# Setup of the cross-attention bias selector moved from the Pool engine to the Vector engine, with its own clearing semaphore

A Trainium2 kernel in raw Bass, reviewed for correctness before it was run.

## The reference

~~~python
import numpy as np
import jax
import jax.numpy as jnp
def _softmax(x, axis=-1):
    return jax.nn.softmax(x, axis=axis)
def _gelu(x):
    return jax.nn.gelu(x, approximate=True)
def _silu(x):
    return jax.nn.silu(x)
def _sigmoid(x):
    return jax.nn.sigmoid(x)
def _layernorm(x, axis=-1, eps=1e-05):
    m = jnp.mean(x, axis=axis, keepdims=True)
    v = jnp.var(x, axis=axis, keepdims=True)
    return (x - m) / jnp.sqrt(v + eps)
def _scatter_add(tgt, idx, src, axis=0):
    return tgt.at[idx].add(src)
def _segment_sum(src, seg, n):
    return jax.ops.segment_sum(src, seg, n)
kernel_name = 'mk_decoder_postln_d1_seqx_r4_ecc4c3'
def setup_inputs(seed: int=0):
    np.random.seed(seed)
    _w = jnp.asarray
    def _rec_inputs():
        import jax
        import jax.numpy as jnp
        _rk = jax.random.key(seed)
        x = -0.0003929 + 0.9999 * jax.random.normal(jax.random.fold_in(_rk, 1), (32, 256, 256), jnp.float32)
        _lenS = 256 - jax.random.randint(jax.random.fold_in(_rk, 7), (32,), 0, max(1, 256 // 4) + 1, jnp.int32)
        _lenS2 = 120 - jax.random.randint(jax.random.fold_in(_rk, 8), (32,), 0, max(1, 120 // 4) + 1, jnp.int32)
        _ctx_1024P = jax.random.normal(jax.random.fold_in(_rk, 11), (32, 16, 256), jnp.float32)
        _ctx_1024c = jax.random.dirichlet(jax.random.fold_in(_rk, 511), 0.3 * jnp.ones((16,), jnp.float32), (32, 120))
        _ctx_1024t = jnp.einsum('bsk,bkd->bsd', _ctx_1024c, _ctx_1024P)
        _ctx_1024t = _ctx_1024t * jax.lax.rsqrt(jnp.mean(jnp.square(_ctx_1024t)) + 1e-12) * 0.953939
        ctx_1024 = 2.81802e-05 + 1.00001 * (_ctx_1024t + 0.3 * jax.random.normal(jax.random.fold_in(_rk, 611), (32, 120, 256), jnp.float32))
        fside_1xSxS2_0 = 0.000675642 + 1.00031 * jax.random.normal(jax.random.fold_in(_rk, 12), (1, 256, 120), jnp.float32)
        return (x, ctx_1024, fside_1xSxS2_0)
    x, ctx_1024, fside_1xSxS2_0 = _rec_inputs()
    def _L0_attn_setup():
        import jax, jax.numpy as jnp
        import numpy as np
        DIM_IN, DIM_K, DIM_V, NH = (256, 256, 256, 16)
        DK, DV = (DIM_K // NH, DIM_V // NH)
        key = jax.random.key(seed)
        kx, kq, kk, kv = jax.random.split(key, 4)
        x = jax.random.normal(kx, (4, 512, DIM_IN), dtype=jnp.float32)
        Wq = jax.random.normal(kq, (DIM_K, DIM_IN), dtype=jnp.float32) / np.sqrt(DIM_IN)
        Wk = jax.random.normal(kk, (DK, DIM_IN), dtype=jnp.float32) / np.sqrt(DIM_IN)
        Wv = jax.random.normal(kv, (DV, DIM_IN), dtype=jnp.float32) / np.sqrt(DIM_IN)
        return {'x': x, 'Wq': Wq, 'Wk': Wk, 'Wv': Wv}
    _L0_attn_all = _L0_attn_setup()
    _L0_attn_in = {k: v for k, v in _L0_attn_all.items() if k in ('Wq', 'Wk', 'Wv')}
    del _L0_attn_all
    def _L0_xattn_setup():
        import jax, jax.numpy as jnp
        import numpy as np
        import math
        D = 256
        B, S = (8, 512)
        def _proj(x, W1, b1, W2, b2):
            h = jnp.einsum('bsd,od->bso', x, W1) + b1
            return jnp.einsum('bsd,od->bso', h, W2) + b2
        key = jax.random.key(seed)
        ks = jax.random.split(key, 8)
        q = jax.random.normal(ks[0], (B, S, D), dtype=jnp.float32)
        k = jax.random.normal(ks[1], (B, S, D), dtype=jnp.float32)
        v1 = jax.random.normal(ks[2], (B, S, D), dtype=jnp.float32)
        mask = jax.random.normal(ks[3], (1, S, S), dtype=jnp.float32)
        lim = 1.0 / math.sqrt(D)
        W1 = jax.random.uniform(ks[4], (D, D), jnp.float32, -lim, lim)
        b1 = jax.random.uniform(ks[5], (D,), jnp.float32, -lim, lim)
        W2 = jax.random.uniform(ks[6], (D, D), jnp.float32, -lim, lim)
        b2 = jax.random.uniform(ks[7], (D,), jnp.float32, -lim, lim)
        return {'q': q, 'k': k, 'v1': v1, 'mask': mask, 'W1': W1, 'b1': b1, 'W2': W2, 'b2': b2}
    _L0_xattn_all = _L0_xattn_setup()
    _L0_xattn_in = {k: v for k, v in _L0_xattn_all.items() if k in ('W1', 'b1', 'W2', 'b2')}
    del _L0_xattn_all
    def _L0_ffn_setup():
        import jax, jax.numpy as jnp
        import numpy as np
        TOP_K = 2
        EPS = 1e-09
        key = jax.random.key(seed)
        ks = jax.random.split(key, 6)
        B, T, D, H, E = (4, 512, 256, 512, 8)
        x = jax.random.normal(ks[0], (B, T, D), dtype=jnp.float32)
        Wg = jax.random.normal(ks[1], (E, D), dtype=jnp.float32) * 0.02
        W1 = jax.random.normal(ks[2], (E, 2 * H, D), dtype=jnp.float32) * 0.02
        b1 = jax.random.normal(ks[3], (E, 2 * H), dtype=jnp.float32) * 0.02
        Wo = jax.random.normal(ks[4], (D, H), dtype=jnp.float32) * 0.02
        bo = jax.random.normal(ks[5], (D,), dtype=jnp.float32) * 0.02
        return {'x': x, 'Wg': Wg, 'W1': W1, 'b1': b1, 'Wo': Wo, 'bo': bo}
    _L0_ffn_all = _L0_ffn_setup()
    _L0_ffn_in = {k: v for k, v in _L0_ffn_all.items() if k in ('Wg', 'W1', 'b1', 'Wo', 'bo')}
    del _L0_ffn_all
    return {'x': x, 'ctx_1024': ctx_1024, 'fside_1xSxS2_0': fside_1xSxS2_0, 'L0_attn_Wq': _L0_attn_in['Wq'], 'L0_attn_Wk': _L0_attn_in['Wk'], 'L0_attn_Wv': _L0_attn_in['Wv'], 'L0_xattn_W1': _L0_xattn_in['W1'], 'L0_xattn_b1': _L0_xattn_in['b1'], 'L0_xattn_W2': _L0_xattn_in['W2'], 'L0_xattn_b2': _L0_xattn_in['b2'], 'L0_ffn_Wg': _L0_ffn_in['Wg'], 'L0_ffn_W1': _L0_ffn_in['W1'], 'L0_ffn_b1': _L0_ffn_in['b1'], 'L0_ffn_Wo': _L0_ffn_in['Wo'], 'L0_ffn_bo': _L0_ffn_in['bo']}
def reference(x, ctx_1024, fside_1xSxS2_0, L0_attn_Wq, L0_attn_Wk, L0_attn_Wv, L0_xattn_W1, L0_xattn_b1, L0_xattn_W2, L0_xattn_b2, L0_ffn_Wg, L0_ffn_W1, L0_ffn_b1, L0_ffn_Wo, L0_ffn_bo):
    import jax
    import jax.numpy as jnp
    def _L0_attn_ref(x, Wq, Wk, Wv):
        import jax, jax.numpy as jnp
        import numpy as np
        DIM_IN, DIM_K, DIM_V, NH = (256, 256, 256, 16)
        DK, DV = (DIM_K // NH, DIM_V // NH)
        B, S, _ = x.shape
        scale = 1.0 / np.sqrt(DK)
        q = (x @ Wq.T).reshape(B, S, NH, DK).transpose(0, 2, 1, 3)
        k = x @ Wk.T
        v = x @ Wv.T
        dist = jnp.einsum('bhqd,bkd->bhqk', q, k) * scale
        dist = jax.nn.softmax(dist, axis=-1)
        att = jnp.einsum('bhqk,bkd->bhqd', dist, v)
        return att.transpose(0, 2, 1, 3).reshape(B, S, DIM_V)
    def _L0_xattn_ref(q, k, v1, mask, W1, b1, W2, b2):
        import jax, jax.numpy as jnp
        import numpy as np
        import math
        D = 256
        B, S = (8, 512)
        def _proj(x, W1, b1, W2, b2):
            h = jnp.einsum('bsd,od->bso', x, W1) + b1
            return jnp.einsum('bsd,od->bso', h, W2) + b2
        qp = _proj(q, W1, b1, W2, b2)
        kp = _proj(k, W1, b1, W2, b2)
        scale = 1.0 / math.sqrt(qp.shape[-1])
        qk = jnp.einsum('bqd,bkd->bqk', qp, kp) * scale
        qk = qk + mask
        attn = jax.nn.softmax(qk, axis=-1)
        return jnp.einsum('bqk,bkd->bqd', attn, v1)
    def _L0_ffn_ref(x, Wg, W1, b1, Wo, bo):
        import jax, jax.numpy as jnp
        import numpy as np
        TOP_K = 2
        EPS = 1e-09
        E = Wg.shape[0]
        gate_logits = jnp.einsum('btd,ed->bte', x, Wg)
        gate_scores = jax.nn.softmax(gate_logits, axis=-1)
        topk_val, topk_idx = jax.lax.top_k(gate_scores, TOP_K)
        topk_val = topk_val / (topk_val.sum(axis=-1, keepdims=True) + EPS)
        comb = (jax.nn.one_hot(topk_idx, E, dtype=x.dtype) * topk_val[..., None]).sum(axis=-2)
        out = jnp.zeros_like(x)
        for e in range(E):
            h = jnp.einsum('btd,hd->bth', x, W1[e]) + b1[e]
            a, b = jnp.split(h, 2, axis=-1)
            g = a * jax.nn.sigmoid(b)
            eo = jnp.einsum('bth,dh->btd', g, Wo) + bo
            out = out + eo * comb[..., e:e + 1]
        return out
    x = _layernorm(x + _L0_attn_ref(x, L0_attn_Wq, L0_attn_Wk, L0_attn_Wv), axis=-1)
    x = _layernorm(x + _L0_xattn_ref(x, ctx_1024, ctx_1024, fside_1xSxS2_0, L0_xattn_W1, L0_xattn_b1, L0_xattn_W2, L0_xattn_b2), axis=-1)
    x = _layernorm(x + _L0_ffn_ref(x, L0_ffn_Wg, L0_ffn_W1, L0_ffn_b1, L0_ffn_Wo, L0_ffn_bo), axis=-1)
    return x
_drawn_inputs = setup_inputs
def setup_inputs(seed=0):
    import zlib
    import numpy as np
    out = dict(_drawn_inputs(seed))
    spreads = {}
    factors = {'L0_xattn_b1': 28.254, 'L0_xattn_b2': 24.952, 'L0_ffn_b1': 8.0, 'L0_ffn_bo': 2.713}
    for name, (base, spread) in spreads.items():
        noise = np.random.default_rng([zlib.crc32(name.encode()), seed]).standard_normal(out[name].shape)
        drawn = base * np.exp(spread * noise) if base else spread * noise
        out[name] = jnp.asarray(drawn.astype(out[name].dtype))
    for name, factor in factors.items():
        out[name] = (out[name] * factor).astype(out[name].dtype)
    return out
~~~

## The kernel before

This version failed with a data race:

~~~text
RaceCondition: Serialization hazard (Pool instruction with Q7 core 2 writing SBUF partitions 32-47 then Pool instruction with Q7 core 0 writing SBUF partitions 32-47): the earlier instruction is Pool instruction #19 and engine Pool is only synchronized with Pool instructions through #18 when the current instruction issues; two Q7 cores both reading, or both writing, the same 16 SBUF partitions at the same time can corrupt data and hang the Pool engine (seen on trn2 hardware). Make the Pool engine wait for the earlier instruction's completion before it issues the current one.
Earlier instruction:
I-480 :  PL Memset wait:S[pool_chain]>=2 out=[dt.float32@vaug_set+16:[[256, 128], [32, 8]]] mode=Const constant=1065353216 
Current instruction:
I-482 :  PL Memset out=[dt.bfloat16@bias_pick_set+4096:[[128, 1], [1, 128]]] mode=Const constant=16256 
~~~

Parts that the change does not touch are left out, as marked.

~~~python
from contextlib import ExitStack
import numpy as np
import concourse.bass as bass
from concourse import mybir
F32 = mybir.dt.float32
BF16 = mybir.dt.bfloat16
F32R = mybir.dt.float32r
U32 = mybir.dt.uint32
ALU = mybir.AluOpType
ACT = mybir.ActivationFunctionType
AX = mybir.AxisListType
P = 128
EPS = 1e-5
GATE_EPS = 1e-9
QPART = (0, 1, 0, 1, 0, 2)
KROWS = 96
VROWS = 16
MROWS = 3
class Step:
    def __init__(self, j, r):
        self.j, self.r = j, r
    def back(self, k):
# ... lines 23 to 38 left out
def attention(nc, ctx, io, dram):
    B, S, D = io["x"].shape
    SC = io["context"].shape[1]
    NH = 16
    DK = D // NH
    DC = D // P
    QC = S // P
    E = io["wg_t"].shape[1]
    UNITS = 16
    SELF_SCALE = DK ** -0.5
    CROSS_SCALE = D ** -0.5
    GROUP = 4 * SC
    NGROUP = B // 4
    STRIDE = dram["stride"]
    def sb(name, shape, dt=F32):
        return ctx.enter_context(nc.sbuf_tensor(name, shape, dt))
    def ps(name, shape, dt=F32):
        return ctx.enter_context(nc.psum_tensor(name, shape, dt))
    def sem(name):
        return ctx.enter_context(nc.semaphore(name))
    qstack = sb("qstack", [P, 4, NH, S], BF16)
    with (nc.sbuf_tensor("w1", [P, DC, D], F32) as w1, nc.sbuf_tensor("w2t", [P, DC, D], F32) as w2t,
          nc.sbuf_tensor("wc", [P, DC, D], F32) as wc, nc.sbuf_tensor("gram", [P, DC, D], F32) as gram,
          nc.sbuf_tensor("ctx_t", [P, DC, 2, GROUP], F32) as ctx_t):
        pass
    PT = 8
# ... lines 65 to 79 left out
    mask = sb("mask", [P, QC, SC])
    bias_pick = sb("bias_pick", [KROWS, P], BF16)
    iota_e = sb("iota_e", [P, QC, E])
    b1c = sb("b1c", [P, DC])
# ... lines 84 to 86 left out
    uvec_all = sb("uvec_all", [P, DC, KROWS])
    cvec_all = sb("cvec_all", [P, DC, KROWS])
    c_dot_c = sb("c_dot_c", [KROWS, 1])
    keymap = sb("keymap", [P, DC, B * SC])
    keybias = sb("keybias", [KROWS, B * SC], BF16)
    bias_full = sb("bias_full", [KROWS, 2, GROUP])
    bias_rest = sb("bias_rest", [KROWS, GROUP])
    vt = sb("vt", [KROWS + VROWS, 2, S])
    ksmall = sb("ksmall", [P, 2, S], BF16)
    vaug = sb("vaug", [P, 4, QC, 32])
    negmax = sb("negmax", [P, 2, NH, QC])
    mrest = sb("mrest", [P, 2, NH, QC])
    mpart = sb("mpart", [P, 2, MROWS, NH, QC], BF16)
    mrows = sb("mrows", [MROWS * NH * QC, 2, P], BF16)
    att_t = sb("att_t", [P, 2, 2 * S])
    rden = sb("rden", [P, 2, QC * 8])
    att = sb("att", [P, 2, QC, D])
    xres = sb("xres", [P, 2, QC, D])
    y1 = sb("y1", [P, 2, QC, D])
    stats1 = sb("stats1", [P, 2, QC, 6])
    mv1 = sb("mv1", [P, 2, QC, 2])
    vare1 = sb("vare1", [P, 2, QC])
    nmean1 = sb("nmean1", [P, 2, QC])
    rstd1 = sb("rstd1", [P, 2, QC])
    shift1 = sb("shift1", [P, 2, QC])
    x1 = sb("x1", [P, 2, QC, D])
    x1t = sb("x1t", [P, 2, DC, S])
    cscore = sb("cscore", [P, 2, QC, SC])
    cnegmax = sb("cnegmax", [P, 2, QC])
    cprob = sb("cprob", [P, 2, QC, SC])
    csum = sb("csum", [P, 2, QC])
    crec = sb("crec", [P, 2, QC])
    cprob_t = sb("cprob_t", [SC, 2, S])
    ctxv = sb("ctxv", [SC, 2, D])
    y2 = sb("y2", [P, 2, QC, D])
    stats2 = sb("stats2", [P, 2, QC, 6])
    mv2 = sb("mv2", [P, 2, QC, 2])
    vare2 = sb("vare2", [P, 2, QC])
    nmean2 = sb("nmean2", [P, 2, QC])
    rstd2 = sb("rstd2", [P, 2, QC])
    shift2 = sb("shift2", [P, 2, QC])
    ROW = D + E + 1
    x2 = sb("x2", [P, 2, QC, ROW])
    x2t = sb("x2t", [P, 2, DC, S])
    logits = sb("logits", [P, 2, QC, E])
    top = sb("top", [P, 2, QC, 8])
    topi = sb("topi", [P, 2, QC, 8], U32)
    topf = sb("topf", [P, 2, QC, 2])
    gneg = sb("gneg", [P, 2, QC])
    gexp = sb("gexp", [P, 2, QC, E])
    gsum = sb("gsum", [P, 2, QC])
    gtop = sb("gtop", [P, 2, QC, 2])
    gden = sb("gden", [P, 2, QC])
    hot = sb("hot", [P, 2, QC, 2, E])
    hotsum = sb("hotsum", [P, 2, QC, E], BF16)
    before = sb("before", [P, P], BF16)
    all_ones = sb("all_ones", [P, P], BF16)
    place = sb("place", [P, 2, QC, E])
    chosen = sb("chosen", [P, 2, QC, 2, E])
    slotf = sb("slotf", [P, 2, QC, 2])
    slots = sb("slots", [P, 2, QC * 2], U32)
    base = dram["base"]
    psS = ps("psS", [P, 2, 512])
    psT = ps("psT", [P, 2, 512])
    psO = ps("psO", [P, 2, 512])
    psA = ps("psA", [P, 512])
    psB = ps("psB", [P, 512])
    names = [
        "projections_loaded", "setup_loaded", "ctx_group_even", "ctx_group_odd", "consts_made", "wc_product", "c_product", "wc_copied", "gram_product",
        "gram_copied", "keymap_product", "keymap_copied", "keybias_split", "bias_link", "vectors_spread",
        "xt_loaded0", "xt_loaded1", "xres_loaded0", "xres_loaded1", "ctxv_loaded0", "ctxv_loaded1",
        "q_stored", "q_stacked0", "q_stacked1", "m_stacked0", "m_stacked1", "x2_stored0", "x2_stored1",
        "dispatched0", "dispatched1",
        "q_projected", "kv_projected", "v_transposed", "max_scored", "m_transposed", "scored", "pv_done", "att_transposed",
        "x1_transposed", "cross_scored", "cprob_transposed", "cross_out", "x2_transposed", "gate_scored", "counted",
        "q1_cast", "kv_cast", "v_copied", "k_mid", "m_copied", "exp_done", "att_copied", "x1t_copied", "cross_exp",
        "cprobt_copied", "x2t_copied", "gate_exp",
        "q_rest", "k_rest", "k_split", "max_reduced", "m_split", "att_normed", "var1_ready", "x1_ready",
        "cross_masked", "y2_ready", "var2_ready", "x2_ready", "gate_max", "hot_ready", "comb_ready", "slots_ready", "slot_link", "stats1_ready",
        "stats2_ready", "den_ready", "m_link", "gate_link", "score_link", "crec_ready",
        "q_split", "y1_ready", "rstd1_ready", "rstd2_ready", "pool_chain",
    ]
    sm = {n: sem(n) for n in names}
    def wait(eng, name, value):
        if isinstance(value, int) and value <= 0:
            return
        eng.wait_ge(sm[name], value)
    def done(b, per=1, k=None):
        k = per if k is None else k
        return per * b.n + k
    def active(b):
        return not b.fixed or 0 <= b.n < B
    def clamp(b):
        return Step(0, B - 1) if b.fixed and b.n >= B else b
    def pipeline(eng, step):
        for r in range(8):
            step(Step(0, r))
        with eng.Fori(2, B // 4) as j:
            for r in range(4):
                step(Step(j, r))
        for r in range(7):
            step(Step(B // 4, r))
    def load_context_group(eng, g):
        name = "ctx_group_odd" if g % 2 else "ctx_group_even"
        eng.dma_start(ctx_t[:, :, g % 2, :],
                      io["context_t"][:, g * GROUP:(g + 1) * GROUP].rearrange("(c p) k -> p c k", p=P)
                      ).then_inc(sm[name], 16)
    def context_group(t, u):
        places = [(0, UNITS)] * 2 + [(n, k) for n in (1, 2) for k in (3, 8, 13)]
        return [g for g in range(NGROUP) if t.fixed and (t.n, u) == places[g]]
    block = ctx.enter_context(nc.Block())
    @block.sync
    def _(sp):
        sp.dma_start(wq[:, :, :], io["wq_t"].rearrange("(c p) o -> p c o", p=P)
                     ).then_inc(sm["projections_loaded"], 16)
        sp.dma_start(wkv[:, :, KROWS:KROWS + VROWS], io["wv_t"].rearrange("(c p) o -> p c o", p=P)
                     ).then_inc(sm["projections_loaded"], 16)
        for k in range(KROWS // DK):
            sp.dma_start(wkv[:, :, k * DK:(k + 1) * DK],
                         io["wk_t"].rearrange("(c p) o -> p c o", p=P)).then_inc(sm["projections_loaded"], 16)
        def load_setup():
            for dst, src in (
                (w1, io["w1"].rearrange("(c p) o -> p c o", p=P)), (w2t, io["w2_t"].rearrange("(c p) o -> p c o", p=P)),
                (wg, io["wg_t"].rearrange("(c p) o -> p c o", p=P)), (mask, io["mask"].rearrange("(c p) k -> p c k", p=P)),
            ):
                sp.dma_start(dst[:, :, :], src).then_inc(sm["setup_loaded"], 16)
            for dst, src in ((b1c, io["b1"]), (b2c, io["b2"])):
                sp.dma_start(dst[:, :], src).then_inc(sm["setup_loaded"], 16)
            for g in range(2):
                load_context_group(sp, g)
        def load_experts(t):
            H2 = dram["b1"].shape[1] // E
            if t.n == B + 1:
                sp.dma_start(dram["bo"][:, :], io["bo"].unsqueeze(0).to_broadcast([P, D])
                             ).then_inc(dram["biases_loaded"], 16)
                for e in range(E):
                    sp.dma_start(dram["b1"][:, e * H2:(e + 1) * H2], io["f1_b"][e].unsqueeze(0).to_broadcast([P, H2])
                                 ).then_inc(dram["biases_loaded"], 16)
            if t.n == B + 3:
                wait(sp, "pv_done", 4 * B)
                wait(sp, "exp_done", UNITS * B)
                for e in range(E):
                    sp.dma_start(dram["w1_raw"][:, :, e * H2:(e + 1) * H2],
                                 io["f1_t"][e].rearrange("(c p) h -> p c h", p=P)
                                 ).then_inc(dram["w1_loaded"][e], 16)
        def load_xt(b):
            if active(b):
                wait(sp, "kv_projected", done(b.back(2)))
                sp.dma_start(xt[:, b.s2], io["x_t"][bass.ds(b.n, 1)].rearrange("o (c p) s -> p (o c) s", p=P)
                             ).then_inc(sm[f"xt_loaded{b.s2}"], 16)
        def step(t):
            load_xt(t)
            if t.fixed and t.n == 0:
                load_setup()
            b = t.back(6)
            if active(b):
                wait(sp, "x2_ready", done(b))
                rows = dram["sum"][0:B * S, :].rearrange("(b s) d -> b s d", s=S)[bass.ds(b.n, 1)]
                sp.dma_start(rows.rearrange("o (c p) d -> p (o c) d", p=P), x2[:, b.s2, :, 0:D]
                             ).then_inc(sm[f"x2_stored{b.s2}"], 16)
            b = t.back(3)
            if active(b):
                wait(sp, "y1_ready", done(b.back(2)))
                sp.dma_start(xres[:, b.s2], io["x"][bass.ds(b.n, 1)].rearrange("o (c p) d -> p (o c) d", p=P)
                             ).then_inc(sm[f"xres_loaded{b.s2}"], 16)
            b = t.back(4)
            if active(b):
                wait(sp, "cross_out", done(b.back(2)))
                sp.dma_start(ctxv[:, b.s2], io["context"][bass.ds(b.n, 1)].rearrange("o k d -> (o k) d")
                             ).then_inc(sm[f"ctxv_loaded{b.s2}"], 16)
            b = t.back(2)
            if active(b):
                wait(sp, "m_copied", done(b))
                sp.dma_start(qstack[KROWS:KROWS + MROWS, b.s4], mrows[:, b.s2]).then_inc(sm[f"m_stacked{b.s2}"], 16)
            b = t
            if active(b):
                wait(sp, "q1_cast", done(b))
                wait(sp, "q_split", done(b, 2))
                sp.dma_start(dram["q"][b.s2].rearrange("t (c p) s -> p t c s", p=P), qpart[:, b.s2]
                             ).then_inc(sm["q_stored"], 16)
                wait(sp, "q_stored", done(b, 16))
                wait(sp, "scored", done(b.back(4), UNITS))
                for i, part in enumerate(QPART):
                    sp.dma_start(qstack[i * DK:(i + 1) * DK, b.s4],
                                 dram["q"][b.s2, part].rearrange("(h d) s -> d h s", d=DK)
                                 ).then_inc(sm[f"q_stacked{b.s2}"], 16)
            if t.fixed:
                load_experts(t)
        pipeline(sp, step)
        for s in range(2):
            sp.wait_ge(sm[f"x2_stored{s}"], 16 * (B // 2))
    @block.gpsimd
    def _(pool):
        pool.memset(ident[:, :], 0.0).then_inc(sm["pool_chain"], 1)
        pool.memset(neg_half[:, :], -0.5)
        pool.memset(neg_one[:, :], -1.0)
        pool.memset(eps_c[:, :], EPS)
        pool.memset(all_ones[:, :], 1.0)
        pool.memset(before[:, :], 1.0)
        pool.iota(base[:, 0, :], pattern=[[STRIDE, E]], base=0, channel_multiplier=0,
                  allow_small_or_imprecise_dtypes=True)
        for s in range(2):
            pool.iota(x2[:, s, :, D + E], pattern=[[P, QC]], base=s * S, channel_multiplier=1,
                      allow_small_or_imprecise_dtypes=True)
        pool.memset(one_c[:, :], 1.0)
        pool.memset(bias_pick[:, :], 0.0)
        pool.iota(iota_e[:, :, :], pattern=[[0, QC], [1, E]], base=0, channel_multiplier=0,
                  allow_small_or_imprecise_dtypes=True)
        pool.memset(vaug[:, :, :, :], 0.0).then_inc(sm["pool_chain"], 1)
        pool.wait_ge(sm["pool_chain"], 2)
        pool.memset(vaug[:, :, :, DK:DK + 1], 1.0)
        for k in range(3):
            pool.memset(bias_pick[32 * k:32 * k + 1, :], 1.0)
        pool.affine_select(out=ident[:, :], in_=ident[:, :], compare_op=ALU.not_equal, fill=1.0, base=0,
                           pattern=[[-1, P]], channel_multiplier=1).then_inc(sm["pool_chain"], 1)
        pool.wait_ge(sm["pool_chain"], 3)
        pool.affine_select(out=before[:, :], in_=before[:, :], compare_op=ALU.is_gt, fill=0.0, base=0,
                           pattern=[[1, P]], channel_multiplier=-1)
        pool.tensor_copy(ident_b[:, :], ident[:, :]).then_inc(sm["consts_made"], 1)
        def rstd(b, var, mv, vare, nmean, out, shift, ready):
            wait(pool, var, done(b))
            pool.tensor_tensor(vare[:, b.s2], mv[:, b.s2, :, 1], eps_c[:, :], ALU.add)
            pool.tensor_tensor(nmean[:, b.s2], mv[:, b.s2, :, 0], neg_one[:, :], ALU.mult).then_inc(sm[ready], 1)
            wait(pool, ready, 3 * b.n + 1)
            pool.tensor_tensor(out[:, b.s2], vare[:, b.s2], neg_half[:, :], ALU.pow).then_inc(sm[ready], 1)
            wait(pool, ready, 3 * b.n + 2)
            pool.tensor_tensor(shift[:, b.s2], nmean[:, b.s2], out[:, b.s2], ALU.mult).then_inc(sm[ready], 1)
        def step(t):
            b7, b6, b4 = t.back(7), t.back(6), t.back(4)
            if active(b6):
                rstd(b6, "var2_ready", mv2, vare2, nmean2, rstd2, shift2, "rstd2_ready")
            if active(t):
                wait(pool, "q_rest", done(t))
                wait(pool, "q_stored", done(t.back(2), 16))
                pool.tensor_tensor(qpart[:, t.s2, 1], qrest[:, t.s2], one_c[:, :].unsqueeze(2).to_broadcast([P, DC, S]),
                                   ALU.mult).then_inc(sm["q_split"], 1)
                wait(pool, "slots_ready", done(b7))
                wait(pool, "q_split", 2 * t.n + 1)
                pool.tensor_tensor(qpart[:, t.s2, 2], qrest[:, t.s2], qpart[:, t.s2, 1], ALU.subtract
                                   ).then_inc(sm["q_split"], 1)
            if active(b7):
                if not active(t):
                    wait(pool, "slots_ready", done(b7))
                for c in range(QC):
                    for k in range(2):
                        pool.indirect_dma_start(
                            out=dram["lists"], out_offset=bass.IndirectOffsetOnAxis(
                                ap=slots[:, b7.s2, 2 * c + k:2 * c + k + 1], axis=0),
                            in_=x2[:, b7.s2, c, :], in_offset=None).then_inc(sm[f"dispatched{b7.s2}"], 16)
            if active(b4):
                wait(pool, "att_normed", done(b4, 2))
                wait(pool, f"xres_loaded{b4.s2}", 16 * b4.half + 16)
                pool.tensor_tensor(y1[:, b4.s2], att[:, b4.s2], xres[:, b4.s2], ALU.add).then_inc(sm["y1_ready"], 1)
                rstd(b4, "var1_ready", mv1, vare1, nmean1, rstd1, shift1, "rstd1_ready")
        pipeline(pool, step)
        for s in range(2):
            pool.wait_ge(sm[f"dispatched{s}"], 2 * QC * 16 * (B // 2))
    @block.tensor
    def _(pe):
        mm = nc.tensor.matmul
        pe.wait_ge(sm["projections_loaded"], 16 * (2 + KROWS // DK))
        pe.wait_ge(sm["consts_made"], 1)
        def fold_projections():
            pe.wait_ge(sm["setup_loaded"], 16 * 6)
            for oc in range(DC):
                for k in range(DC):
                    last = mm(psO[:, oc, 0:D], w2t[:, k, oc * P:(oc + 1) * P], w1[:, k, :], start=k == 0,
                              stop=k == DC - 1)
            last.then_inc(sm["wc_product"], 1)
            for oc in range(DC):
                for k in range(DC):
                    last = mm(psT[:, 0, oc:oc + 1], w2t[:, k, oc * P:(oc + 1) * P], b1c[:, k:k + 1], start=k == 0,
                              stop=k == DC - 1)
            last.then_inc(sm["c_product"], 1)
            pe.wait_ge(sm["wc_copied"], 2)
            for ic in range(DC):
                for k in range(DC):
                    mm(psO[:, ic, 0:D], wc[:, k, ic * P:(ic + 1) * P], wc[:, k, :], start=k == 0, stop=k == DC - 1)
            for ic in range(DC):
                for k in range(DC):
                    mm(psT[:, 1, ic:ic + 1], wc[:, k, ic * P:(ic + 1) * P], cvec[:, k:k + 1], start=k == 0,
                       stop=k == DC - 1)
            pe.wait_ge(sm["vectors_spread"], 1)
            for k in range(DC):
                last = mm(psA[0:KROWS, 0:1], cvec_all[:, k, :], cvec[:, k:k + 1], start=k == 0, stop=k == DC - 1)
            last.then_inc(sm["gram_product"], 1)
            pe.wait_ge(sm["gram_copied"], 2)
            pe.wait_ge(sm["vectors_spread"], 2)
        def map_contexts(g):
            pe.wait_ge(sm["ctx_group_odd" if g % 2 else "ctx_group_even"], 16 * (g // 2 + 1))
            if g >= 1:
                pe.wait_ge(sm["keymap_copied"], 3 * g)
            for ic in range(DC):
                for k in range(DC):
                    mm(psO[:, ic, 0:GROUP], gram[:, k, ic * P:(ic + 1) * P], ctx_t[:, k, g % 2, :],
                       start=k == 0, stop=k == DC - 1)
            for k in range(DC):
                last = mm(psT[0:KROWS, 0, 0:GROUP], uvec_all[:, k, :], ctx_t[:, k, g % 2, :], start=k == 0,
                          stop=k == DC - 1)
            last.then_inc(sm["keymap_product"], 1)
        bank_a = {"x1_transposed": ("x1t_copied", 5, 1, 1), "cross_scored": ("score_link", 5, 1, 1),
                  "m_transposed": ("m_copied", 2, 1, 1), "att_transposed0": ("att_normed", 4, 2, 1),
# ... lines 389 to 420 left out
        def step(t):
            b1, b2, b3, b4, b5, b6 = (t.back(k) for k in range(1, 7))
            for u in range(UNITS):
# ... lines 424 to 443 left out
                if u == 4 and active(b5):
                    wait(pe, "x1t_copied", done(b5))
                    bank_read(bank_a, t, "cross_scored")
                    for c in range(QC):
                        for k in range(DC):
                            mm(psA[:, c * SC:(c + 1) * SC], x1t[:, b5.s2, k, c * P:(c + 1) * P],
                               keymap[:, k, bass.ds(b5.n * SC, SC)], start=k == 0, stop=False)
                        last = mm(psA[:, c * SC:(c + 1) * SC], bias_pick[:, :], keybias[:, bass.ds(b5.n * SC, SC)],
                                  start=False, stop=True)
                    last.then_inc(sm["cross_scored"], 1)
# ... lines 454 to 543 left out
            if t.fixed and t.n == 2:
                wait(pe, "keymap_copied", 3 * NGROUP)
                wait(pe, "keybias_split", NGROUP)
        pipeline(pe, step)
    @block.scalar
    def _(act):
        copy = nc.scalar.copy
        act.wait_ge(sm["consts_made"], 1)
        def copy_projections():
# ... lines 553 to 557 left out
            for ic in range(DC):
                last = copy(gram[:, ic, :], psO[:, ic, 0:D])
            last.then_inc(sm["gram_copied"], 1)
            act.wait_ge(sm["gram_copied"], 2)
        def copy_keymap(g):
            act.wait_ge(sm["keymap_product"], g + 1)
            for ic in range(DC):
                nc.scalar.activation(keymap[:, ic, g * GROUP:(g + 1) * GROUP], psO[:, ic, 0:GROUP], ACT.Identity,
                                     bias=uvec[:, ic:ic + 1]).then_inc(sm["keymap_copied"], 1)
            if g + 2 < NGROUP:
                load_context_group(act, g + 2)
# ... lines 569 to 595 left out
                    wait(act, "q_stored", done(t.back(2), 16))
                    copy(qpart[:, t.s2, 0].rearrange("p c s -> p (c s)"), psB[:, :]).then_inc(sm["q1_cast"], 1)
                if u == 4 and active(b6):
                    wait(act, f"x2_stored{b6.s2}", 16 * b6.half)
                    wait(act, "x2_transposed", done(b6.back(2)))
                    wait(act, f"dispatched{b6.s2}", 2 * QC * 16 * b6.half)
                    norm(x2, rstd2, shift2, y2, b6, "rstd2_ready", "x2_ready")
                if u == 6 and active(b6):
                    wait(act, "x2_transposed", done(b6))
                    wait(act, "gate_scored", done(b6.back(2)))
                    copy(x2t[:, b6.s2].rearrange("p c s -> p (c s)"), psB[:, :]).then_inc(sm["x2t_copied"], 1)
                if u == 7 and active(b2):
                    wait(act, "m_transposed", done(b2))
                    wait(act, f"m_stacked{b2.s2}", 16 * b2.half)
                    copy(mrows[:, b2.s2], psA[0:MROWS * NH * QC, 0:P // 2].bitcast(BF16)).then_inc(sm["m_copied"], 1)
                if u == 7 and active(b5):
                    wait(act, "cross_masked", done(b5))
                    wait(act, "cprob_transposed", done(b5.back(2)))
                    wait(act, "y2_ready", done(b5.back(2)))
                    for c in range(QC):
                        last = nc.scalar.activation(cprob[:, b5.s2, c, :], cscore[:, b5.s2, c, :], ACT.Exp,
                                                    bias=cnegmax[:, b5.s2, c:c + 1],
                                                    accum_out=csum[:, b5.s2, c:c + 1])
                    last.then_inc(sm["cross_exp"], 1)
                if u == 10 and active(b5):
                    wait(act, "cprob_transposed", done(b5))
                    wait(act, "cross_out", done(b5.back(2)))
                    copy(cprob_t[:, b5.s2], psB[0:SC, 0:S]).then_inc(sm["cprobt_copied"], 1)
                if u == 11 and active(b6):
                    wait(act, "gate_max", done(b6))
                    wait(act, "comb_ready", done(b6.back(2)))
                    for c in range(QC):
                        nc.scalar.activation(gexp[:, b6.s2, c, :], logits[:, b6.s2, c, :], ACT.Exp,
                                             bias=gneg[:, b6.s2, c:c + 1], accum_out=gsum[:, b6.s2, c:c + 1])
                        last = nc.scalar.activation(gtop[:, b6.s2, c, :], top[:, b6.s2, c, 0:2], ACT.Exp,
                                                    bias=gneg[:, b6.s2, c:c + 1])
                    last.then_inc(sm["gate_exp"], 1)
                if u == 12 and active(t):
                    wait(act, "kv_projected", done(t))
                    wait(act, "v_transposed", done(t.back(2)))
                    wait(act, "scored", UNITS * (t.n - 3))
                    copy(vt[KROWS:KROWS + VROWS, t.s2], psB[KROWS:KROWS + VROWS, 0:S]).then_inc(sm["v_copied"], 1)
                    copy(kstack[0:KROWS, t.s4], psB[0:KROWS, 0:S]).then_inc(sm["kv_cast"], 1)
                if u == 13 and active(t):
                    wait(act, "k_rest", done(t))
                    copy(kstack[32:64, t.s4], krest[32:64, t.s2])
                    copy(ksmall[64:80, t.s2], krest[64:80, t.s2]).then_inc(sm["k_mid"], 1)
                if u == 14 and active(t):
                    wait(act, "v_transposed", done(t))
                    wait(act, "pv_done", 4 * (t.n - 3))
                    copy(vaug[:, t.s4, :, 0:DK], psB[:, S:S + QC * DK].rearrange("p (c d) -> p c d", c=QC)
                         ).then_inc(sm["v_copied"], 1)
                if active(b3):
                    wait(act, "scored", UNITS * b3.n + u + 1)
                    if u % 4 == 0:
                        wait(act, "pv_done", 4 * b3.n + u // 4 - 1)
                    nc.scalar.activation(probs[:, u % PT, :], psT[:, u % 2, :], ACT.Exp, scale=SELF_SCALE
                                         ).then_inc(sm["exp_done"], 1)
                    if u == 11:
                        copy_att(b3, 0)
            if t.fixed and t.n == 0:
                copy_projections()
            for g in context_group(t, UNITS):
                copy_keymap(g)
        pipeline(act, step)
    @block.vector
    def _(dve):
        v = nc.vector
        v.memset(kstack[KROWS:KROWS + MROWS], 1.0)
        dve.wait_ge(sm["consts_made"], 1)
        def copy_vectors():
            dve.wait_ge(sm["setup_loaded"], 16 * 6)
            dve.wait_ge(sm["c_product"], 1)
            v.tensor_tensor(cvec[:, :], psT[:, 0, 0:DC], b2c[:, :], ALU.add).then_inc(sm["wc_copied"], 1)
            dve.wait_ge(sm["wc_copied"], 2)
            v.tensor_copy(cvec_all[:, :, :], cvec[:, :].unsqueeze(2).to_broadcast([P, DC, KROWS])
                          ).then_inc(sm["vectors_spread"], 1)
            dve.wait_ge(sm["gram_product"], 1)
            v.tensor_copy(uvec[:, :], psT[:, 1, 0:DC])
            v.tensor_copy(c_dot_c[:, :], psA[0:KROWS, 0:1]).then_inc(sm["gram_copied"], 1)
            dve.wait_ge(sm["gram_copied"], 2)
            v.tensor_copy(uvec_all[:, :, :], uvec[:, :].unsqueeze(2).to_broadcast([P, DC, KROWS])
                          ).then_inc(sm["vectors_spread"], 1)
        def copy_keybias(g):
            part = keybias[:, g * GROUP:(g + 1) * GROUP]
            full = bias_full[:, g % 2, :]
            dve.wait_ge(sm["keymap_product"], g + 1)
            v.tensor_scalar(full, psT[0:KROWS, 0, 0:GROUP], c_dot_c[:, :], None, ALU.add
                            ).then_inc(sm["keymap_copied"], 1)
            dve.wait_ge(sm["keymap_copied"], 3 * g + 1)
            v.tensor_copy(part, full).then_inc(sm["bias_link"], 1)
            dve.wait_ge(sm["bias_link"], 3 * g + 1)
            for low, high in ((32, 64), (64, 96)):
                last = v.tensor_tensor(bias_rest[low:high], full[low:high], part[low:high], ALU.subtract)
            last.then_inc(sm["bias_link"], 1)
            dve.wait_ge(sm["bias_link"], 3 * g + 2)
            for low, high in ((32, 64), (64, 96)):
                last = v.tensor_copy(part[low:high], bias_rest[low:high])
            last.then_inc(sm["bias_link"], 1)
            dve.wait_ge(sm["bias_link"], 3 * g + 3)
            v.tensor_tensor(part[64:96], bias_rest[64:96], part[64:96], ALU.subtract).then_inc(sm["keybias_split"], 1)
        def stats(y, out, b, name):
            for c in range(QC):
                last = v.bn_stats(out[:, b.s2, c, :], y[:, b.s2, c, :])
            last.then_inc(sm[name], 1)
        def moments(out, mv, b, name):
            for c in range(QC):
                last = v.bn_aggr(mv[:, b.s2, c, :], out[:, b.s2, c, :])
            last.then_inc(sm[name], 1)
        def att_view(b, g):
            return psA[:, :].rearrange("p (c j k) -> p c j k", c=QC, k=32), rden[:, g].rearrange("p (c j) -> p c j", c=QC)
        def att_reciprocal(b, g):
            view, rec = att_view(b, g)
            wait(dve, "att_transposed", 2 * b.n + g + 1)
            v.reciprocal(rec, view[:, :, :, DK]).then_inc(sm["den_ready"], 1)
        def att_norm(b, g):
            view, rec = att_view(b, g)
            wait(dve, "y1_ready", done(b.back(2)))
            wait(dve, "den_ready", 2 * b.n + g + 1)
            v.tensor_tensor(att[:, b.s2, :, g * P:(g + 1) * P].rearrange("p c (j k) -> p c j k", k=DK),
                            view[:, :, :, 0:DK], rec.unsqueeze(3).to_broadcast([P, QC, 8, DK]), ALU.mult
                            ).then_inc(sm["att_normed"], 1)
        def split_max(b, k):
            m, r, part = negmax[:, b.s2], mrest[:, b.s2], mpart[:, b.s2]
            if k == 0:
                wait(dve, "max_reduced", UNITS * (b.n + 1))
                wait(dve, "m_transposed", done(b.back(2)))
                v.tensor_copy(part[:, 0], m).then_inc(sm["m_link"], 1)
                return
            wait(dve, "m_link", 3 * b.n + k)
            if k == 1:
                v.tensor_tensor(r, m, part[:, 0], ALU.subtract).then_inc(sm["m_link"], 1)
            elif k == 2:
                v.tensor_copy(part[:, 1], r).then_inc(sm["m_link"], 1)
            else:
                v.tensor_tensor(part[:, 2], r, part[:, 1], ALU.subtract).then_inc(sm["m_split"], 1)
        def step(t):
            b1, b2, b4, b5, b6, b7 = (t.back(k) for k in (1, 2, 4, 5, 6, 7))
            gate = lambda k: dve.wait_ge(sm["gate_link"], done(b6, 7, k))
# ... lines 735 to 874 left out
def experts(nc, ctx, io, dram):
    base = dram["base"]
    T, D = dram["sum"].shape
    T -= P
    E, _, H2 = io["f1_t"].shape
    H = H2 // 2
    DC, HC = D // P, H // P
    ROW = D + E + 1
    STRIDE = dram["stride"]
    TILES = 2 * T // P + E
    def sb(name, shape, dt=F32):
        return ctx.enter_context(nc.sbuf_tensor(name, shape, dt))
    def ps(name, shape, dt=F32):
        return ctx.enter_context(nc.psum_tensor(name, shape, dt))
# ... lines 889 to 911 left out
    with nc.sbuf_tensor("wo_raw", [P, HC, D], F32) as wo_raw:
# ... lines 913 to 936 left out
    sm = {n: ctx.enter_context(nc.semaphore(n)) for n in names}
# ... lines 938 to 953 left out
    POOL_SPLITS = (1, 4, 6)
# ... lines 955 to 1164 left out
def final_norm(nc, ctx, io, dram):
    T, D = dram["sum"].shape
    T -= P
    QC = 4
    B = T // (P * QC)
    def sb(name, shape, dt=F32):
        return ctx.enter_context(nc.sbuf_tensor(name, shape, dt))
# ... lines 1172 to 1184 left out
    sm = {n: ctx.enter_context(nc.semaphore(n)) for n in names}
# ... lines 1186 to 1263 left out
def decoder_layer(nc, io, out):
    B, S, D = io["x"].shape
    E = io["wg_t"].shape[1]
    H2 = io["f1_b"].shape[1]
    T = B * S
    stride = T + P
    with ExitStack() as ctx:
        dram = {
            "q": nc.dram_tensor("q_parts", (2, 3, D, S), BF16, kind="Internal").ap(),
            "sum": nc.dram_tensor("sums", (T + P, D), F32, kind="Internal").ap(),
            "lists": nc.dram_tensor("lists", (E * stride + P, D + E + 1), F32, kind="Internal").ap(),
            "base": ctx.enter_context(nc.sbuf_tensor("base", [P, 2, E], F32)),
            "b1": ctx.enter_context(nc.sbuf_tensor("f_b1", [P, E * H2], F32)),
            "bo": ctx.enter_context(nc.sbuf_tensor("f_bo", [P, D], F32)),
            "biases_loaded": ctx.enter_context(nc.semaphore("biases_loaded")),
            "w1_loaded": [ctx.enter_context(nc.semaphore(f"w1_loaded{e}")) for e in range(E)],
# ... lines 1280 to 1282 left out
        with nc.sbuf_tensor("w1_raw", [P, D // P, E * H2], F32) as w1_raw:
# ... lines 1284 to 1287 left out
def kernel(**inputs):
# ... lines 1289 to 1291 left out
    D = a["x"].shape[2]
# ... lines 1293 to 1313 left out
    for name, array in laid.items():
        array = np.ascontiguousarray(array)
        arrays[f"in_{name}"] = array
        io[name] = nc.dram_tensor(f"in_{name}", array.shape, mybir.dt.from_np(array.dtype), kind="ExternalInput").ap()
    out = nc.dram_tensor("out", a["x"].shape, F32, kind="ExternalOutput").ap()
# ... lines 1319 to 1322 left out
~~~

## The change

The selector `bias_pick` has ones in rows 0, 32 and 64, so one bf16 matmul adds the three parts of the split key bias to the cross scores. Its one-row fills made a different Q7 core write partitions 32-47 than the preceding full-height memset did. The change builds the selector on the Vector engine instead. That engine clears the selector, waits on a new semaphore `pick_cleared`, and then writes the three rows before its main work.

~~~diff
--- before.py
+++ after.py
@@ -152,9 +152,9 @@
     psA = ps("psA", [P, 512])
     psB = ps("psB", [P, 512])
     names = [
         "projections_loaded", "setup_loaded", "ctx_group_even", "ctx_group_odd", "consts_made", "wc_product", "c_product", "wc_copied", "gram_product",
-        "gram_copied", "keymap_product", "keymap_copied", "keybias_split", "bias_link", "vectors_spread",
+        "gram_copied", "keymap_product", "keymap_copied", "keybias_split", "bias_link", "vectors_spread", "pick_cleared",
         "xt_loaded0", "xt_loaded1", "xres_loaded0", "xres_loaded1", "ctxv_loaded0", "ctxv_loaded1",
         "q_stored", "q_stacked0", "q_stacked1", "m_stacked0", "m_stacked1", "x2_stored0", "x2_stored1",
         "dispatched0", "dispatched1",
         "q_projected", "kv_projected", "v_transposed", "max_scored", "m_transposed", "scored", "pv_done", "att_transposed",
@@ -288,16 +288,13 @@
         for s in range(2):
             pool.iota(x2[:, s, :, D + E], pattern=[[P, QC]], base=s * S, channel_multiplier=1,
                       allow_small_or_imprecise_dtypes=True)
         pool.memset(one_c[:, :], 1.0)
-        pool.memset(bias_pick[:, :], 0.0)
         pool.iota(iota_e[:, :, :], pattern=[[0, QC], [1, E]], base=0, channel_multiplier=0,
                   allow_small_or_imprecise_dtypes=True)
         pool.memset(vaug[:, :, :, :], 0.0).then_inc(sm["pool_chain"], 1)
         pool.wait_ge(sm["pool_chain"], 2)
         pool.memset(vaug[:, :, :, DK:DK + 1], 1.0)
-        for k in range(3):
-            pool.memset(bias_pick[32 * k:32 * k + 1, :], 1.0)
         pool.affine_select(out=ident[:, :], in_=ident[:, :], compare_op=ALU.not_equal, fill=1.0, base=0,
                            pattern=[[-1, P]], channel_multiplier=1).then_inc(sm["pool_chain"], 1)
         pool.wait_ge(sm["pool_chain"], 3)
         pool.affine_select(out=before[:, :], in_=before[:, :], compare_op=ALU.is_gt, fill=0.0, base=0,
@@ -661,8 +658,12 @@
     @block.vector
     def _(dve):
         v = nc.vector
         v.memset(kstack[KROWS:KROWS + MROWS], 1.0)
+        v.memset(bias_pick[:, :], 0.0).then_inc(sm["pick_cleared"], 1)
+        dve.wait_ge(sm["pick_cleared"], 1)
+        for k in range(3):
+            v.memset(bias_pick[32 * k:32 * k + 1, :], 1.0)
         dve.wait_ge(sm["consts_made"], 1)
         def copy_vectors():
             dve.wait_ge(sm["setup_loaded"], 16 * 6)
             dve.wait_ge(sm["c_product"], 1)
~~~

## The check

The check is the build for the chip, then a run in the instruction-level simulator with its race detector on. The run must end, and the outputs must be finite and agree with the reference within bounds. The ways it can end:

A. it passes
B. a data race: two accesses to the same memory (SBUF, PSUM or DRAM) that nothing orders, a PSUM bank conflict among them
C. a semaphore race: a wait that different increments can meet, or an increment or clear that is not ordered with a wait and can change what the wait sees
D. deadlock or hang: instructions wait on each other for ever, whether the build finds the cycle, the simulator stops, or the run times out
E. NaN or inf turns up in an output or on the way
F. wrong values: finite, but they differ from the reference by more than the check allows
G. a read of memory that was never written or still holds another tile's data, or an access out of bounds
H. the build refuses the kernel: no space, an operand or instruction that the hardware rules do not allow, or a check of the builder such as low-precision accumulation
I. the chip stops the program with an error

## The review, before the run

**The reported hazard.** The one-row Pool memsets at partitions 32 and 64 are gone. Every Pool instruction left in the shown setup starts at partition 0. No partition group is handed from one Q7 core to another there. `pool_chain` still counts 1, 2, 3 against waits for 2 and 3, so removing uncounted memsets changes nothing.

**Vector writes of `bias_pick`.** The zero fill and the row fills overlap on one engine. `dve.wait_ge(sm["pick_cleared"], 1)` separates them, and only that memset raises the semaphore. The three rows are disjoint and start at 0, 32 and 64. A bf16 memset in SBUF is legal. All 96 rows are written, so the K=96 matmul reads no unwritten byte.

**PE read of `bias_pick`.** `consts_made` no longer covers it. PE still waits `vectors_spread` >= 1 and >= 2 in `fold_projections`, and later Vector instructions raise that semaphore. PE also waits `keybias_split` = NGROUP at t.n == 2. The first read needs `active(b5)`, so t.n >= 5. Safe.

**Space and counts.** One semaphore is added, giving about 86 in this list. No SBUF is added. The self-wait on `pick_cleared` cannot block.

**Split numerics and the `bias_link` chain.** Rows 0-31 hold bf16(full), rows 32-63 the rounded rest, and rows 64-95 the rest of the rest. `bias_link` rises three times per group, by the Vector engine only, and the waits are 3g+1, 3g+2 and 3g+3. `bias_full` alternates by g % 2. Reuse of `bias_rest` is covered by the next group's first `bias_link` wait. Each `tensor_tensor` takes both inputs from the same quadrant.

**Shared setup semaphores.** `wc_copied` and `gram_copied` each get one increment from ScalarE and one from the Vector engine. Every shown wait asks for 2, the full count, so no shown wait depends on which arrives first.

**Least trusted: `keymap_copied` in `copy_keybias`.** Per group it gets three increments. Two come from ScalarE, one per activation into `keymap[:, ic, ...]`. One comes from the Vector `tensor_scalar` that writes `full`. PE waits 3*g before mapping group g, so the count is exactly 3g when `keymap_product` reaches g+1. Both engines then start with nothing ordering them.

The Vector engine next runs `dve.wait_ge(sm["keymap_copied"], 3 * g + 1)` and then `v.tensor_copy(part, full)`. For g = 0 the wait is for 1. ScalarE's first activation can supply that 1 while the Vector `tensor_scalar` is still writing `bias_full`.

By the errata cycle table on the Vector page of the Trainium skill, 480 fp32 columns from PSUM cost about (120+480)/0.96 = 625 ns on the Vector engine. They cost about (172+480)/1.2 = 543 ns on ScalarE, plus about 93 ns for its pointer bias. Either can finish first.

The same page says that the engine's drain does not make a same-engine read after write safe, so this wait is the only protection for `full`. It proves nothing about the `tensor_scalar`. The same holds for every g, since each group starts at 3g. A wait for 3g+3, or a semaphore raised only by the Vector engine, would be sound.

This code is unchanged, but the earlier run stopped in Pool setup at I-482, before any context group was mapped. That run therefore says nothing in its favour. The detector should object at the first group. The natural report is a wait that either engine's increment can meet. If ScalarE arrives first and memory is checked first, the report would be an unordered read of `bias_full`.

**Other places.** `ctx_t` reload follows `keymap_product`, `uvec` reaches ScalarE through PE's `vectors_spread` wait, and the PSUM banks in setup are separated by the full-count waits.

A 14%, B 29%, C 48%, D 2%, E 1%, F 3%, G 1%, H 1%, I 1%

Forecast: C

## The result

The version failed with a semaphore race.

~~~text
SemaphoreRace: DVE (I-5471) waits for semaphore $120 keymap_copied >= 1, which can be met by DVE (I-5469) (incremented it to 1) and also by Activation (I-4113) (incremented it to 2), Activation (I-4114) (incremented it to 3): on hardware the wait may pass after either.
~~~

## The repair

A later version passed the same check. Against the failing version:

~~~diff
--- before.py
+++ after.py
@@ -366,19 +366,20 @@
             pe.wait_ge(sm["vectors_spread"], 1)
             for k in range(DC):
                 last = mm(psA[0:KROWS, 0:1], cvec_all[:, k, :], cvec[:, k:k + 1], start=k == 0, stop=k == DC - 1)
             last.then_inc(sm["gram_product"], 1)
             pe.wait_ge(sm["gram_copied"], 2)
             pe.wait_ge(sm["vectors_spread"], 2)
         def map_contexts(g):
             pe.wait_ge(sm["ctx_group_odd" if g % 2 else "ctx_group_even"], 16 * (g // 2 + 1))
             if g >= 1:
-                pe.wait_ge(sm["keymap_copied"], 3 * g)
+                pe.wait_ge(sm["keymap_copied"], 2 * g)
+                pe.wait_ge(sm["bias_link"], 4 * g - 3)
             for ic in range(DC):
                 for k in range(DC):
                     mm(psO[:, ic, 0:GROUP], gram[:, k, ic * P:(ic + 1) * P], ctx_t[:, k, g % 2, :],
                        start=k == 0, stop=k == DC - 1)
             for k in range(DC):
                 last = mm(psT[0:KROWS, 0, 0:GROUP], uvec_all[:, k, :], ctx_t[:, k, g % 2, :], start=k == 0,
                           stop=k == DC - 1)
             last.then_inc(sm["keymap_product"], 1)
         bank_a = {"x1_transposed": ("x1t_copied", 5, 1, 1), "cross_scored": ("score_link", 5, 1, 1),
@@ -533,19 +534,19 @@
                                                    ident[KROWS:KROWS + VROWS, KROWS:KROWS + VROWS])
                     last.then_inc(sm["v_transposed"], 1)
                 if u % 4 == 1 and u > 4 and active(b3):
                     pv(b3, u // 4 - 1)
             if t.fixed and t.n == 0:
                 fold_projections()
             for g in context_group(t, UNITS):
                 map_contexts(g)
             if t.fixed and t.n == 2:
-                wait(pe, "keymap_copied", 3 * NGROUP)
+                wait(pe, "keymap_copied", 2 * NGROUP)
                 wait(pe, "keybias_split", NGROUP)
         pipeline(pe, step)
     @block.scalar
     def _(act):
         copy = nc.scalar.copy
         act.wait_ge(sm["consts_made"], 1)
         def copy_projections():
             act.wait_ge(sm["wc_product"], 1)
             for oc in range(DC):
@@ -676,30 +677,30 @@
             v.tensor_copy(c_dot_c[:, :], psA[0:KROWS, 0:1]).then_inc(sm["gram_copied"], 1)
             dve.wait_ge(sm["gram_copied"], 2)
             v.tensor_copy(uvec_all[:, :, :], uvec[:, :].unsqueeze(2).to_broadcast([P, DC, KROWS])
                           ).then_inc(sm["vectors_spread"], 1)
         def copy_keybias(g):
             part = keybias[:, g * GROUP:(g + 1) * GROUP]
             full = bias_full[:, g % 2, :]
             dve.wait_ge(sm["keymap_product"], g + 1)
             v.tensor_scalar(full, psT[0:KROWS, 0, 0:GROUP], c_dot_c[:, :], None, ALU.add
-                            ).then_inc(sm["keymap_copied"], 1)
-            dve.wait_ge(sm["keymap_copied"], 3 * g + 1)
+                            ).then_inc(sm["bias_link"], 1)
+            dve.wait_ge(sm["bias_link"], 4 * g + 1)
             v.tensor_copy(part, full).then_inc(sm["bias_link"], 1)
-            dve.wait_ge(sm["bias_link"], 3 * g + 1)
+            dve.wait_ge(sm["bias_link"], 4 * g + 2)
             for low, high in ((32, 64), (64, 96)):
                 last = v.tensor_tensor(bias_rest[low:high], full[low:high], part[low:high], ALU.subtract)
             last.then_inc(sm["bias_link"], 1)
-            dve.wait_ge(sm["bias_link"], 3 * g + 2)
+            dve.wait_ge(sm["bias_link"], 4 * g + 3)
             for low, high in ((32, 64), (64, 96)):
                 last = v.tensor_copy(part[low:high], bias_rest[low:high])
             last.then_inc(sm["bias_link"], 1)
-            dve.wait_ge(sm["bias_link"], 3 * g + 3)
+            dve.wait_ge(sm["bias_link"], 4 * g + 4)
             v.tensor_tensor(part[64:96], bias_rest[64:96], part[64:96], ALU.subtract).then_inc(sm["keybias_split"], 1)
         def stats(y, out, b, name):
             for c in range(QC):
                 last = v.bn_stats(out[:, b.s2, c, :], y[:, b.s2, c, :])
             last.then_inc(sm[name], 1)
         def moments(out, mv, b, name):
             for c in range(QC):
                 last = v.bn_aggr(mv[:, b.s2, c, :], out[:, b.s2, c, :])
             last.then_inc(sm[name], 1)
~~~

## Which parts matter

Each of these was run through the same check:

- only the part of the repair at lines 685 to 688 (from `).then_inc(sm["keymap_copied"], 1)`) of the failing version: failed with a data race ("RaceCondition: Single-core race (core 0) / READ(bias_rest) without proper synchronization with prior op WRITE(bias_rest) which is DVE instruction #16, but this READ is only synchronized with DVE instructions through #15. / Prior Instruction I-5473 : DVE TensorTensor wait:S[bias_link]>=2 out=[dt.float32@bias_rest_set+15360:[[480, 32], [1, 480]]] in=[dt.float32@bias_full_set+30720:[[960, 32], [1, 480]], dt.bfloat16@keybias_set+122880:[[3840, 32], [1, 480]]] op=AluOpType.subtract ")
- the repair without its part at lines 375 to 375 (from `pe.wait_ge(sm["keymap_copied"], 3 * g)`) of the failing version: deadlocked ("DeadlockException: Deadlock detected! / simulate(): machine quiescent with 45 timeline(s) still parked — deadlock: /   core 0 I-1082: parked on DeviceAcquire { device: Engine { engine: PE, component: WAIT_STAGE }, role: OTHER, parts: DeviceParts { mask: 65535, mode: 0 } }")
- the repair without its part at lines 542 to 542 (from `wait(pe, "keymap_copied", 3 * NGROUP)`) of the failing version: deadlocked ("DeadlockException: Deadlock detected! / simulate(): machine quiescent with 15 timeline(s) still parked — deadlock: /   core 0 I-108: parked on SemWait { wait: SyncWait { sync_type: semaphore, id: 159, ant_name: Some("m_copied"), wait_mode: sem_ge_imm, wait_value: Some(2), wait_reg: None }, receive_overhead_ns: 0 }")
- the repair without its part at lines 692 to 692 (from `dve.wait_ge(sm["bias_link"], 3 * g + 2)`) of the failing version: failed with a data race ("RaceCondition: Single-core race (core 0) / READ(bias_rest) without proper synchronization with prior op WRITE(bias_rest) which is DVE instruction #16, but this READ is only synchronized with DVE instructions through #15. / Prior Instruction I-5480 : DVE TensorTensor wait:S[bias_link]>=2 out=[dt.float32@bias_rest_set+15360:[[480, 32], [1, 480]]] in=[dt.float32@bias_full_set+30720:[[960, 32], [1, 480]], dt.bfloat16@keybias_set+122880:[[3840, 32], [1, 480]]] op=AluOpType.subtract ")
- the repair without its part at lines 696 to 696 (from `dve.wait_ge(sm["bias_link"], 3 * g + 3)`) of the failing version: failed with a data race ("RaceCondition: Single-core race (core 0) / READ(keybias) without proper synchronization with prior op WRITE(keybias) which is DVE instruction #19, but this READ is only synchronized with DVE instructions through #17. / Prior Instruction I-5484 : DVE TensorCopy out=[dt.bfloat16@keybias_set+245760:[[3840, 32], [1, 480]]] in=[dt.float32@bias_rest_set+30720:[[480, 32], [1, 480]]]  update:S[bias_link]++1")
- only the part of the repair at lines 375 to 375 (from `pe.wait_ge(sm["keymap_copied"], 3 * g)`) of the failing version: failed with a semaphore race, as before

## Why

**The fault.** `keymap_copied` has two producers that nothing orders within a group. D is 256, so DC is 2. `copy_keymap(g)` on ScalarE raises the semaphore twice, once per activation (`).then_inc(sm["keymap_copied"], 1)`). `copy_keybias(g)` on the Vector engine raises it once, on the `tensor_scalar` that writes `full`. The Vector engine then relies on `dve.wait_ge(sm["keymap_copied"], 3 * g + 1)` to order `v.tensor_copy(part, full)` after that `tensor_scalar`.

PE maps group g only once the count is 3g. Both engines then start on the same `keymap_product` >= g+1. The next increment, to 3g+1, may come from either of them.

**The message.** The wait is for >= 1, which is 3g+1 at g = 0. In the simulated run the Vector increment took the count to 1, and the two ScalarE increments took it to 2 and 3. The right producer came first in that run, yet the tool lists both ScalarE activations as increments that could have met the wait, and the first of them alone would do.

**Why it appeared now.** PE, ScalarE and the Vector engine all wait for `consts_made`, which ends the Pool setup. The earlier version stopped inside that setup, at I-482. The move of `bias_pick` and `pick_cleared` let the run get further. It has nothing to do with this fault, and the passing version keeps it.

**The repair.** The `tensor_scalar` now raises `bias_link`, which only the Vector engine raises, and the copy waits for 4g+1. Only that `tensor_scalar` can supply this value. This is a cure: the wait now proves that `full` is written.

The other edits follow from the move, and the partial runs show it:

- `bias_link` now rises four times per group, so each later wait moves up. With lines 685 to 688 alone, the old wait 3g+2 at g = 0 asks for 2. The copy into `part` already gives 2, while the `bias_rest` subtraction gives 3, hence the race on `bias_rest`. The repair without line 692 fails in the same way.
- Without line 696, the wait for 3 is met by the subtraction. The copy into `part[64:96]` gives 4, hence the race on `keybias`.
- `keymap_copied` now rises only twice per group. Without the change at line 375, PE's wait for 3 at g = 1 stands before the matmul that would raise `keymap_product` to 2. ScalarE's `copy_keymap(1)` waits for that 2 before it can increment again. PE waits with the count at 2, and the run deadlocks.
- Without the change at line 542, PE waits for 3 * 8 = 24 while ScalarE supplies only 16. That deadlocks. The printed wait for `m_copied` >= 2 is consistent with a waiter further down, since PE stops at the end of its step with t.n == 2.
- Line 375 alone leaves the two producers in place, and the semaphore race stays.

Line 375 also adds `pe.wait_ge(sm["bias_link"], 4 * g - 3)`. That is the value raised by group g-1's `tensor_scalar`, 4(g-1)+1, and it protects `psT[0:KROWS, 0, ...]` from being overwritten before the Vector engine has read it. No run isolates this wait from the 2g wait on the same line.

**Not settled.** A smaller repair would be to keep the shared semaphore and wait for `3 * g + 3` before the copy. PE's 3g gate bounds the count, so only all three increments reach that value. Not run.

## On a chip

The missing order is real on a chip: the Trainium skill's VectorE page says that a Vector op can read stale what the previous Vector op wrote when no semaphore stands between them, and here the wait may pass on ScalarE's increment. How much the outputs would suffer is not shown: `bias_rest` is computed as `full` minus the same `part`, so a finite stale value would largely cancel, while garbage from a never-written `bias_full` might not.

## The review in hindsight

The forecast was right in letter, semaphore and trip. The deciding step was to count the producers of each shared semaphore per group instead of staying with the edited lines: "For g = 0 the wait is for 1. ScalarE's first activation can supply that 1". It treated `wc_copied` and `gram_copied`, which also have two producers, as safe because their waits ask for the full count, and the tool did not object to them before it reached `keymap_copied`.

The review also noted that the earlier run had stopped in Pool setup and so gave this unchanged code no support. The `consts_made` waits bear that out.

It weighed a data race as the second choice, for the case that ScalarE came first. In the run the Vector engine came first, and the wait itself was what the tool reported; what it would report in the other order is not shown. Its suggested `3g+3` wait agrees with the counts but was not run.

## What to carry to other kernels

When a semaphore has more than one producer, a wait is sound only if its value needs the increment of the one producer it is meant to prove; check whether a wait below the full count can be met by another engine's increments alone. After a repair that lets a run get further, check the unchanged code behind the old stopping point as if it were new. When an increment moves to another semaphore, recount every wait on both: here each stale count tested brought either a data race or a deadlock.
